# A change to a kernel

A Trainium2 kernel in Tile for eight cores. Each change is traced through the code before it is run; then its result is given, and at the end why.

## The inputs

From the reference program:

~~~python
kernel_name = 'mk_seq_preln_d1_jaxref_r8_dd4255'
~~~

The reference program's inputs, by name, type and shape, before any split over the cores:

~~~text
L0_attn_x: bfloat16 [2, 1024, 128]
L0_attn_nu_log: bfloat16 [64]
L0_attn_theta_log: bfloat16 [64]
L0_attn_gamma_log: bfloat16 [64]
L0_attn_B_re: bfloat16 [64, 128]
L0_attn_B_im: bfloat16 [64, 128]
L0_attn_C_re: bfloat16 [128, 64]
L0_attn_C_im: bfloat16 [128, 64]
L0_attn_D: bfloat16 [128, 128]
L0_ffn_Wr1: bfloat16 [128, 32]
L0_ffn_br1: bfloat16 [32]
L0_ffn_Wr2: bfloat16 [32, 8]
L0_ffn_br2: bfloat16 [8]
L0_ffn_Ws1: bfloat16 [128, 512]
L0_ffn_bs1: bfloat16 [512]
L0_ffn_Ws2: bfloat16 [512, 128]
L0_ffn_bs2: bfloat16 [128]
L0_ffn_We1: bfloat16 [8, 128, 512]
L0_ffn_be1: bfloat16 [8, 512]
L0_ffn_We2: bfloat16 [8, 512, 128]
L0_ffn_be2: bfloat16 [8, 128]
~~~

## The kernel

This version passes the check below.

~~~python
import math
import concourse.bass as bass
import concourse.tile as tile
from concourse import mybir
from concourse.libnrt import (
    PhysicalAddress,
    get_dma_mask_from_physical,
    logical_to_physical_core_id,
)
F32 = mybir.dt.float32
BF16 = mybir.dt.bfloat16
I32 = mybir.dt.int32
U32 = mybir.dt.uint32
AF = mybir.ActivationFunctionType
OP = mybir.AluOpType
ET = mybir.EngineType
N_ARMS = 512
CHUNK = 256
LN_EPS = 1e-5
def input_shard_spec():
    return {"L0_attn_x": ("core_a", ("core_b", "hbm"), None)}
def _phys(arm, rank):
    base = arm.logical - arm.logical % 8
    node = int(arm) // 128
    lg = base + rank
    return logical_to_physical_core_id(lg % 128, node & 1, trn_type="TRN2")
def _route(arm, rank):
    dst = PhysicalAddress.from_phys(_phys(arm, rank))
    mask = get_dma_mask_from_physical(arm.pa.phys % 128, dst.phys)
    return dst, mask
def _lowest(mask, n):
    out = 0
    for e in range(16):
        if mask >> e & 1 and n:
            out |= 1 << e
            n -= 1
    return out
def kernel(tc: tile.TileContext, ins: dict, outs: list) -> None:
    nc = tc.nc
    I = {k.replace("L0_attn_", "").replace("L0_ffn_", "f_"): v for k, v in ins.items()}
    out = outs[0]
    sb = tc.sbuf_pool(name="sb", bufs=1)
    ps = tc.psum_pool(name="ps", bufs=1)
    with sb as pool, ps as pp, nc.allow_low_precision(reason="bf16 activations"), \
            nc.allow_non_contiguous_dma(reason="small params"):
        _body(tc, nc, I, out, pool, pp)
def _body(tc, nc, I, out, pool, pp):
    groups = [list(range(8))]
    recv = [nc.dram_tensor(f"recv{h}", (7, 128, 128), BF16) for h in range(2)]
    gin = pool.tile([128, 3], BF16, name="gin")
    order = {ET.PE, ET.Activation, ET.DVE, ET.Pool, ET.SP}
    with tc.manual_schedule(engines=order):
        _work(tc, nc, I, out, pool, pp, recv, gin, groups)
def _work(tc, nc, I, out, pool, pp, recv, gin, groups):
    V, S, G, T, SP = nc.vector, nc.scalar, nc.gpsimd, nc.tensor, nc.sync
    E = 9
    def sbt(shape, dt, name):
        return pool.tile(shape, dt, name=name)
    def pst(shape, dt, tag):
        return pp.tile(shape, dt, name=tag, tag=tag, bufs={"A": 4, "B": 3, "D": 1}[tag])
    def spin(n):
        t = pst([128, 128], F32, "D")
        for _ in range(n):
            T.matmul(t[:], dz[:], dz[:], start=True, stop=True)
    lam = sbt([128, 3], BF16, "lam")
    x_sb = sbt([128, 2, 128], BF16, "x_sb")
    bcat = sbt([128, 128], BF16, "bcat")
    ccat = sbt([128, 192], BF16, "ccat")
    d_sb = sbt([128, 128], BF16, "d_sb")
    w1 = sbt([128, E, 512], BF16, "w1")
    w1t = sbt([128, E, 512], BF16, "w1t")
    w2 = sbt([128, E, 4, 128], BF16, "w2")
    wr1 = sbt([128, 32], BF16, "wr1")
    wr1t = sbt([128, 32], BF16, "wr1t")
    wr2 = sbt([33, 8], BF16, "wr2")
    b2 = sbt([E, 128], BF16, "b2")
    def dup(v):
        a = v[:]
        return bass.AP(a.tensor, a.offset, [[0, 2], [1, 64], [1, 1]])
    def row(v):
        return v[:].rearrange("(o i) -> o i", o=1)
    SP.dma_start(out=x_sb[:], in_=I["x"][0].rearrange("(h p) f -> p h f", p=128))
    SP.dma_start(out=lam[:, 0:1], in_=dup(I["theta_log"]))
    SP.dma_start(out=lam[:, 1:2], in_=dup(I["nu_log"]))
    SP.dma_start(out=bcat[0:64, :], in_=I["B_re"][:, :])
    SP.dma_start(out=bcat[64:128, :], in_=I["B_im"][:, :])
    SP.dma_start(out=lam[:, 2:3], in_=dup(I["gamma_log"]))
    SP.dma_start(out=ccat[:, 0:64], in_=I["C_re"][:, :])
    SP.dma_start(out=ccat[:, 64:128], in_=I["C_im"][:, :])
    SP.dma_start(out=d_sb[:], in_=I["D"][:, :])
    sched1 = (1, 2, 3, 0, 4, 5, 6, 7, 8)
    def load_w1(e, n=1):
        if e:
            SP.dma_start(out=w1[:, e:e + n, :], in_=I["f_We1"][e - 1:e - 1 + n].rearrange("e c i -> c e i"))
        else:
            SP.dma_start(out=w1[:, 0, :], in_=I["f_Ws1"][:, :])
    def load_w2(e, n=1):
        if e:
            SP.dma_start(out=w2[:, e:e + n],
                         in_=I["f_We2"][e - 1:e - 1 + n].rearrange("e (p b) c -> p e b c", b=4))
        else:
            SP.dma_start(out=w2[:, 0], in_=I["f_Ws2"].rearrange("(p b) c -> p b c", b=4))
    load_w1(1, 2)
    load_w1(3)
    load_w1(0)
    load_w1(4)
    load_w1(5)
    SP.dma_start(out=wr1[:], in_=I["f_Wr1"][:, :])
    SP.dma_start(out=wr1t[127:128, :], in_=row(I["f_br1"]))
    load_w1(6)
    SP.dma_start(out=w1t[127:128, 1:9, :], in_=I["f_be1"][:, :].rearrange("(o e) i -> o e i", o=1))
    SP.dma_start(out=w1t[127:128, 0, :], in_=row(I["f_bs1"]))
    SP.dma_start(out=wr2[0:32, :], in_=I["f_Wr2"][:, :])
    SP.dma_start(out=wr2[32:33, :], in_=row(I["f_br2"]))
    load_w1(7, 2)
    load_w2(1, 2)
    load_w2(3, 2)
    SP.dma_start(out=b2[0:8, :], in_=I["f_be2"][:, :])
    SP.dma_start(out=b2[8:9, :], in_=row(I["f_bs2"]))
    load_w2(0)
    load_w2(5, 2)
    load_w2(7, 2)
    for h in range(2):
        SP.dma_start(out=recv[h][:].rearrange("r m c -> r (m c)"),
                     in_=I["f_We1"][0:7, 0:32, :].rearrange("e p c -> e (p c)"))
    iq = sbt([128, 256], BF16, "iq")
    ident = iq[:, 0:128]
    proj = sbt([128, 128], BF16, "proj")
    cst = sbt([128, 8], F32, "cst")
    sg = sbt([128, 2], F32, "sg")
    zx = sbt([128, 256], BF16, "zx")
    r1 = sbt([33, 256], BF16, "r1")
    wgt = sbt([128, 2, 9], BF16, "wgt")
    stat = sbt([128, 2, 9], F32, "stat")
    stat2 = sbt([128, 2, 9], F32, "stat2")
    warm = sbt([128, 1], F32, "warm")
    dz = sbt([128, 128], BF16, "dz")
    V.memset(dz[:], 0.0)
    V.memset(cst[:, 0:1], math.pi / 2)
    S.activation(warm[:], cst[:, 0:1], AF.Silu)
    V.memset(iq[:], 0.0)
    V.memset(cst[:, 1:2], math.e)
    V.memset(cst[:, 2:3], math.exp(-1.0))
    V.memset(cst[:, 3:5], -0.5)
    V.memset(cst[:, 5:6], 256.0)
    V.memset(cst[:, 6:7], 0.0)
    V.memset(sg[:], -1.0)
    V.memset(sg[0:64, 0:1], 1.0)
    for st in (stat, stat2):
        V.memset(st[:, :, 6:9], 0.0)
        V.memset(st[:, :, 8:9], 128 * LN_EPS)
    V.memset(proj[:], 0.0)
    V.memset(gin[:], 0.0)
    V.memset(wgt[:], 1.0)
    V.memset(zx[:], 1.0)
    V.memset(r1[32:33, :], 1.0)
    def fill(dst, ncol, base, val):
        G.affine_select(out=dst, in_=dst, pattern=[[-1, ncol]], compare_op=OP.not_equal,
                        fill=val, base=base, channel_multiplier=1)
    tpos = sbt([128, 256], F32, "tpos")
    for arm in tc.SwitchCoreId([ET.Pool], n=N_ARMS):
        G.iota(tpos[:], pattern=[[1, 256]], base=CHUNK * (arm.logical % 4), channel_multiplier=0,
               allow_small_or_imprecise_dtypes=True)
    fill(ident, 128, 0, 1.0)
    fill(iq[:, 128:192], 64, -64, 1.0)
    fill(iq[:, 192:256], 64, 0, -1.0)
    fill(proj[:], 128, 0, 1.0)
    G.affine_select(out=proj[:], in_=proj[:], pattern=[[0, 128]], compare_op=OP.not_equal,
                    fill=-1.0, base=-127, channel_multiplier=1)
    tsc = sbt([128, 256], F32, "tsc")
    V.tensor_scalar(out=tsc[:], in0=tpos[:], scalar1=1.0 / (2 * math.pi), scalar2=None, op0=OP.mult)
    spin(30)
    par = sbt([128, 8], F32, "par")
    mv1 = sbt([128, 2, 2], F32, "mv1")
    rstd = sbt([128, 2], F32, "rstd")
    kint = sbt([128, 256], I32, "kint")
    frac = sbt([128, 2, 256], F32, "frac")
    cs = sbt([128, 2, 256], BF16, "cs")
    G.tensor_tensor(out=par[:, 0:1], in0=cst[:, 1:2], in1=lam[:, 0:1], op=OP.pow)
    for j in range(2):
        V.bn_stats(out=stat[:, j, 0:6], in_=x_sb[:, j])
    for j in range(2):
        V.bn_aggr(out=mv1[:, j], in_=stat[:, j])
    G.tensor_tensor(out=rstd[:], in0=mv1[:, :, 1], in1=cst[:, 3:5], op=OP.pow)
    V.tensor_scalar(out=kint[:], in0=tsc[:], scalar1=par[:, 0:1], scalar2=None, op0=OP.mult)
    V.scalar_tensor_tensor(out=frac[:, 1], in0=tsc[:], scalar=par[:, 0:1], in1=kint[:],
                           op0=OP.mult, op1=OP.subtract)
    G.tensor_tensor(out=par[:, 1:2], in0=cst[:, 1:2], in1=lam[:, 1:2], op=OP.pow)
    wT = pst([128, 256], F32, "B")
    T.matmul(wT[:], bcat[:], iq[:], start=True, stop=True)
    spin(5)
    bu = sbt([128, 2, 128], BF16, "bu")
    S.activation(cs[:, 1], frac[:, 1], AF.Sin, scale=2 * math.pi)
    S.activation(frac[:, 0], frac[:, 1], AF.Abs)
    S.copy(bu[:].rearrange("p k n -> p (k n)"), wT[:])
    G.tensor_tensor(out=par[:, 3:4], in0=cst[:, 2:3], in1=par[:, 1:2], op=OP.pow)
    xh = sbt([128, 2, 128], BF16, "xh")
    xT_ps = pst([128, 2, 128], BF16, "B")
    xT = sbt([128, 256], BF16, "xT")
    for j in range(2):
        V.tensor_scalar(out=xh[:, j], in0=x_sb[:, j], scalar1=mv1[:, j, 0:1], scalar2=rstd[:, j:j + 1],
                        op0=OP.subtract, op1=OP.mult)
        T.transpose(xT_ps[:, j], xh[:, j], ident)
    V.tensor_copy(out=xT[:], in_=xT_ps[:].rearrange("p h t -> p (h t)"))
    S.activation(cs[:, 0], frac[:, 0], AF.Sin, scale=-2 * math.pi, bias=cst[:, 0:1])
    uv = pst([128, 2, 256], F32, "A")
    spin(4)
    for k in (1, 0):
        T.matmul(uv[:, k], bu[:, k], xT[:], start=True, stop=True)
    V.tensor_copy(out=ccat[:, 128:192], in_=ccat[:, 0:64])
    G.tensor_tensor(out=par[:, 2:3], in0=cst[:, 1:2], in1=lam[:, 2:3], op=OP.pow)
    gam = sbt([128, 2], F32, "gam")
    G.tensor_tensor(out=gam[:], in0=sg[:], in1=par[:, 2:3].to_broadcast([128, 2]), op=OP.mult)
    G.tensor_tensor(out=par[:, 4:5], in0=par[:, 3:4], in1=cst[:, 5:6], op=OP.pow)
    iota8 = sbt([128, 2, 8], F32, "iota8")
    G.iota(iota8[:], pattern=[[0, 2], [1, 8]], base=0, channel_multiplier=0,
           allow_small_or_imprecise_dtypes=True)
    rpow = sbt([128, 256], BF16, "rpow")
    csr = sbt([128, 2, 256], BF16, "csr")
    rot = sbt([128, 2, 256], BF16, "rot")
    for k in (1, 0):
        V.tensor_tensor(out=rot[:, k], in0=uv[:, k], in1=cs[:, k], op=OP.mult)
    win = sbt([128, 256], BF16, "win")
    V.tensor_tensor(out=win[:], in0=rot[:, 0], in1=rot[:, 1], op=OP.add)
    gs = sbt([128, 256], BF16, "gs")
    V.tensor_tensor_scan(out=gs[:], data0=par[:, 3:4].to_broadcast([128, 256]), data1=win[:],
                         initial=0.0, op0=OP.mult, op1=OP.add)
    with tc.collective(replica_groups=groups, shared_outs=[gin[:]], sems=1, alternate_barrier_sems=True) as cc:
        for arm in tc.SwitchCoreId([ET.Pool], n=N_ARMS):
            rank = arm.logical % 8
            q = rank % 4
            if q == 3:
                cc.wait_entry_barrier(synchronizes=[gin[:]])
            for d in range(1, 4 - q):
                dst, mask = _route(arm, rank + d)
                cc.remote_dma(gin[:, 3 - d:4 - d], gs[:, 255:256], remote_sem=cc.sems[0],
                              pid=dst.pnc, routing_id=dst.rid, dma_engine_mask=_lowest(mask, 2))
            if q:
                cc.wait_inc(cc.sems[0], 2 * q, acquire=[gin[:]])
    cT = pst([128, 2, 128], BF16, "B")
    T.transpose(cT[:, 0], ccat[:, 0:128], ident)
    T.transpose(cT[:, 1], ccat[:, 64:192], ident)
    dTp = pst([128, 128], BF16, "B")
    T.transpose(dTp[:], d_sb[:], ident)
    kc = sbt([128, 2, 128], BF16, "kc")
    for k in range(2):
        S.activation(kc[:, k], cT[:, k], AF.Copy, scale=gam[:, k:k + 1])
    dT = sbt([128, 128], BF16, "dT")
    S.copy(dT[:], dTp[:])
    def fold(e, eng):
        wp = pst([128, 512], F32, "A")
        T.matmul(wp[:], proj[:], w1[:, e], start=True, stop=True)
        if eng is S:
            S.copy(w1t[0:127, e], wp[0:127])
        else:
            V.tensor_copy(out=w1t[0:127, e], in_=wp[0:127])
    for e in sched1[0:4]:
        fold(e, S)
    ypt = [pst([128, 128], F32, "B") for _ in range(2)]
    yp = [t[:] for t in ypt]
    pcs = sbt([128, 2, 256], BF16, "pcs")
    for k in range(2):
        V.tensor_tensor(out=pcs[:, k], in0=cs[:, k], in1=gs[:], op=OP.mult)
    V.tensor_tensor_scan(out=rpow[:], data0=par[:, 3:4].to_broadcast([128, 256]),
                         data1=cst[:, 6:7].to_broadcast([128, 256]),
                         initial=1.0, op0=OP.mult, op1=OP.add)
    for k in range(2):
        V.tensor_tensor(out=csr[:, k], in0=cs[:, k], in1=rpow[:], op=OP.mult)
    def toks(t, h):
        return t[:, h * 128:(h + 1) * 128]
    for j, y in enumerate(yp):
        T.matmul(y, ident, x_sb[:, j], start=True, stop=False)
        T.matmul(y, toks(xT[:], j), dT[:], start=False, stop=False)
        T.matmul(y, toks(pcs[:, 0], j), kc[:, 0], start=False, stop=False)
        T.matmul(y, toks(pcs[:, 1], j), kc[:, 1], start=False, stop=False)
    wr2h = sbt([33, 8], BF16, "wr2h")
    wrp = pst([128, 32], F32, "B")
    T.matmul(wrp[:], proj[:], wr1[:], start=True, stop=True)
    S.copy(wr1t[0:127, :], wrp[0:127, :])
    g0 = sbt([128, 3], F32, "g0")
    V.tensor_tensor_scan(out=g0[:], data0=par[:, 4:5].to_broadcast([128, 3]), data1=gin[:],
                         initial=0.0, op0=OP.mult, op1=OP.add)
    kg = sbt([128, 2, 128], BF16, "kg")
    for k in range(2):
        V.tensor_scalar(out=kg[:, k], in0=kc[:, k], scalar1=g0[:, 2:3], scalar2=None, op0=OP.mult)
        for j, y in enumerate(yp):
            T.matmul(y, toks(csr[:, k], j), kg[:, k], start=False, stop=(k == 1))
    fold(sched1[4], S)
    fold(sched1[5], S)
    mv2 = sbt([128, 2, 2], F32, "mv2")
    rs2 = sbt([128, 2], F32, "rs2")
    yc = sbt([128, 2, 128], BF16, "yc")
    xn = sbt([128, 2, 128], BF16, "xn")
    acc = sbt([128, 2, 128], F32, "acc")
    for h in range(2):
        V.bn_stats(out=stat2[:, h, 0:6], in_=yp[h])
    for h in range(2):
        V.bn_aggr(out=mv2[:, h], in_=stat2[:, h])
    G.tensor_tensor(out=rs2[:], in0=mv2[:, :, 1], in1=cst[:, 3:5], op=OP.pow)
    for e in (6, 7, 8):
        fold(e, S)
    spin(8)
    for h in range(2):
        V.tensor_scalar(out=yc[:, h], in0=yp[h], scalar1=mv2[:, h, 0:1], scalar2=None, op0=OP.subtract)
    V.tensor_scalar(out=wr2h[:], in0=wr2[:], scalar1=0.5, scalar2=None, op0=OP.mult)
    zp = [pst([128, 128], BF16, t) for t in "DA"]
    for h in range(2):
        V.tensor_scalar(out=xn[:, h], in0=yc[:, h], scalar1=rs2[:, h:h + 1], scalar2=None, op0=OP.mult)
        T.transpose(zp[h][:], xn[:, h], ident)
    for h in range(2):
        V.tensor_copy(out=zx[0:127, 128 * h:128 * h + 128], in_=zp[h][0:127, :])
    for h in range(2):
        S.copy(acc[:, h], yp[h])
    hss = {}
    def up_mm(e, g):
        hp = pst([128, 2, 256], F32, "A")
        for k in range(2):
            T.matmul(hp[:, k], w1t[:, e, 2 * g + k::4], zx[:], start=True, stop=True)
        return hp
    def up(e, g):
        up_act(e, g, up_mm(e, g))
    def up_act(e, g, hp):
        hs = pool.tile([128, 2, 256], BF16, name="hs", tag="hs", bufs=12)
        S.activation(hs[:], hp[:], AF.Silu)
        hss[e, g] = hs
    def down(e, h, o):
        for b in range(4):
            hs = hss[e, b // 2]
            T.matmul(o, hs[:, b % 2, h * 128:(h + 1) * 128], w2[:, e, b],
                     start=(b == 0), stop=(b == 3 and e > 0))
    w = sbt([128, 2, 8], F32, "w")
    res = [sbt([128, 128], BF16, f"res{h}") for h in range(2)]
    def combine(e, h, o):
        V.scalar_tensor_tensor(out=acc[:, h] if e < 8 else res[h][:], in0=o,
                               scalar=w[:, h, e - 1:e], in1=acc[:, h],
                               op0=OP.mult, op1=OP.add)
    rp = pst([32, 256], F32, "D")
    T.matmul(rp[:], wr1t[:], zx[:], start=True, stop=True)
    V.tensor_scalar(out=r1[0:32, :], in0=rp[:], scalar1=0.0, scalar2=None, op0=OP.max)
    up(1, 0)
    up(1, 1)
    u20 = up_mm(2, 0)
    lp = pst([128, 2, 8], F32, "D")
    for h in range(2):
        T.matmul(lp[:, h], r1[:, h * 128:(h + 1) * 128], wr2h[:], start=True, stop=True)
    rt = sbt([128, 2, 48], F32, "rt")
    m8, th, rc, eq0, eq1, sc = (rt[:, :, 8 * k:8 * k + 8] for k in range(6))
    idx = sbt([128, 2, 8], U32, "idx")
    idf = sbt([128, 2, 8], F32, "idf")
    wab = sbt([128, 2, 2, 8], F32, "wab")
    for h in range(2):
        V.max(out=m8[:, h], in_=lp[:, h])
    V.tensor_tensor(out=th, in0=m8[:, :, 0:1].to_broadcast([128, 2, 8]), in1=m8, op=OP.subtract)
    S.activation(th, th, AF.Tanh)
    up_act(2, 0, u20)
    for h in range(2):
        V.max_index(out=idx[:, h], in_max=m8[:, h], in_values=lp[:, h])
    V.tensor_copy(out=idf[:, :, 0:2], in_=idx[:, :, 0:2])
    for k, eq in enumerate((eq0, eq1)):
        V.tensor_tensor(out=eq, in0=iota8[:], in1=idf[:, :, k:k + 1].to_broadcast([128, 2, 8]),
                        op=OP.is_equal)
    V.tensor_scalar(out=th, in0=th, scalar1=1.0, scalar2=None, op0=OP.add)
    V.tensor_scalar(out=eq0, in0=eq0, scalar1=0.5, scalar2=None, op0=OP.mult)
    V.reciprocal(out=rc, in_=th)
    V.scalar_tensor_tensor(out=wab[:, 0], in0=eq1, scalar=0.5, in1=eq0, op0=OP.mult, op1=OP.add)
    V.tensor_reduce(out=sc[:, :, 0:1], in_=rc, axis=mybir.AxisListType.X, op=OP.add)
    V.scalar_tensor_tensor(out=wab[:, 1], in0=eq1, scalar=-0.5, in1=eq0, op0=OP.mult, op1=OP.add)
    V.tensor_scalar(out=sc[:, :, 1:2], in0=sc[:, :, 0:1], scalar1=-4.0, scalar2=16.0, op0=OP.mult, op1=OP.add)
    V.reciprocal(out=sc[:, :, 2:3], in_=sc[:, :, 1:2])
    V.scalar_tensor_tensor(out=sc[:, :, 3:4], in0=rc[:, :, 1:2], scalar=1.0, in1=sc[:, :, 2:3],
                           op0=OP.subtract, op1=OP.mult)
    obank = {}
    def down2(e):
        obank[e] = pst([128, 2, 128], F32, "B")
        for h in range(2):
            down(e, h, obank[e][:, h])
    def combine2(e):
        for h in range(2):
            combine(e, h, obank[e][:, h])
    up(2, 1)
    up(3, 0)
    up(3, 1)
    S.activation(sc[:, :, 4:5], sc[:, :, 3:4], AF.Tanh)
    for h in range(2):
        V.scalar_tensor_tensor(out=w[:, h], in0=wab[:, 1, h], scalar=sc[:, h, 4:5], in1=wab[:, 0, h],
                               op0=OP.mult, op1=OP.add)
    V.tensor_copy(out=wgt[:, :, 0:8], in_=w[:])
    down2(1)
    up(0, 0)
    up(0, 1)
    down2(2)
    combine2(1)
    up(4, 0)
    up(4, 1)
    down2(3)
    combine2(2)
    up(5, 0)
    up(5, 1)
    wts = sbt([9, 2, 128], BF16, "wts")
    wtp = pst([9, 2, 128], BF16, "D")
    for h in range(2):
        T.transpose(wtp[:, h], wgt[:, h, :], ident)
    V.tensor_copy(out=wts[:], in_=wtp[:])
    combine2(3)
    down2(4)
    combine2(4)
    up(6, 0)
    up(6, 1)
    o0 = pst([128, 2, 128], F32, "D")
    for h in range(2):
        down(0, h, o0[:, h])
        T.matmul(o0[:, h], wts[:, h], b2[:], start=False, stop=True)
    V.tensor_tensor(out=acc[:], in0=acc[:], in1=o0[:], op=OP.add)
    up(7, 0)
    up(7, 1)
    up(8, 0)
    down2(5)
    combine2(5)
    up(8, 1)
    with tc.collective(replica_groups=groups, shared_outs=[recv[0][:], recv[1][:]], sems=2, alternate_barrier_sems=True) as cc:
        def ship(h):
            for arm in tc.SwitchCoreId([ET.Pool], n=N_ARMS):
                rank = arm.logical % 8
                if rank:
                    dst, mask = _route(arm, 0)
                    if rank < 4:
                        mask &= ~_route(arm, 4)[1] if mask & ~_route(arm, 4)[1] else mask
                    cc.remote_dma(recv[h][rank - 1], res[h][:],
                                  remote_sem=cc.sems[h], pid=dst.pnc, routing_id=dst.rid,
                                  dma_engine_mask=_lowest(mask, 8))
                elif h:
                    cc.wait_entry_barrier(synchronizes=[recv[0][:], recv[1][:]])
                    for k in range(2):
                        cc.wait_inc(cc.sems[k], 7 * 8, acquire=[recv[k][:]])
        def own(h):
            S.dma_start(out=out[0, 128 * h:128 * h + 128, :], in_=res[h][:])
        tags = {(6, 0): "B", (7, 0): "B", (6, 1): "A", (8, 0): "B", (7, 1): "A", (8, 1): "A"}
        for (e, h), tag in tags.items():
            o = pst([128, 128], F32, tag)
            down(e, h, o[:])
            combine(e, h, o[:])
            if e == 8 and h == 0:
                ship(0)
            if e == 8:
                own(h)
        ship(1)
        for h in range(2):
            SP.dma_start(
                out=out.rearrange("b (q h m) c -> h (b q) (m c)", q=4, h=2)[h, 1:8],
                in_=recv[h][:].rearrange("r m c -> r (m c)"),
            )
~~~

## The check

Each version is built for the chip and then run in the instruction-level simulator with its race detector on. The run must end, and the outputs must be finite and agree with the reference within bounds. A version can fail by a data race, a semaphore race, a deadlock, NaN or inf, wrong values, a read of memory that it has not written, or a refusal by the build. The simulator fills memory that was never written with NaN and refuses most reads of bytes that still belong to an earlier tile. Tile gives a tile its slot at its first write; tiles of one tag take their slots in the order in which the code first writes them, while other ready work may be reordered; a deadlock over slots is found when the kernel is built. The race detector takes semaphore waits and drains, with what follows from them, as order. Queue order serves between TensorE's matmuls and transposes, except in the row-tile case below; on another engine it does not order a compute instruction's write after an earlier compute instruction's read, whatever the distance. It also counts as data races, when nothing orders them, two engines on one PSUM bank and 32-partition quadrant, reads included; two matmuls from different row tiles of one tiling mode into one bank and quadrant; and two Pool instructions in which different Q7 cores both read or both write the same 16 partitions, the cores being counted from each operand's start partition. A wait on an engine's compute instruction covers its earlier compute instructions. Most reads of SBUF or PSUM bytes last written under another tensor's name are refused, padding included.

## Change 1, to the kernel above

~~~diff
--- before.py
+++ after.py
@@ -46,7 +46,7 @@
         _body(tc, nc, I, out, pool, pp)
 def _body(tc, nc, I, out, pool, pp):
     groups = [list(range(8))]
-    recv = [nc.dram_tensor(f"recv{h}", (7, 128, 128), BF16) for h in range(2)]
+    recv = nc.dram_tensor("recv", (2, 8, 128, 128), BF16)
     gin = pool.tile([128, 3], BF16, name="gin")
     order = {ET.PE, ET.Activation, ET.DVE, ET.Pool, ET.SP}
     with tc.manual_schedule(engines=order):
@@ -85,9 +85,6 @@
     SP.dma_start(out=bcat[0:64, :], in_=I["B_re"][:, :])
     SP.dma_start(out=bcat[64:128, :], in_=I["B_im"][:, :])
     SP.dma_start(out=lam[:, 2:3], in_=dup(I["gamma_log"]))
-    SP.dma_start(out=ccat[:, 0:64], in_=I["C_re"][:, :])
-    SP.dma_start(out=ccat[:, 64:128], in_=I["C_im"][:, :])
-    SP.dma_start(out=d_sb[:], in_=I["D"][:, :])
     sched1 = (1, 2, 3, 0, 4, 5, 6, 7, 8)
     def load_w1(e, n=1):
         if e:
@@ -101,28 +98,28 @@
         else:
             SP.dma_start(out=w2[:, 0], in_=I["f_Ws2"].rearrange("(p b) c -> p b c", b=4))
     load_w1(1, 2)
-    load_w1(3)
+    SP.dma_start(out=ccat[:, 0:64], in_=I["C_re"][:, :])
+    SP.dma_start(out=ccat[:, 64:128], in_=I["C_im"][:, :])
+    load_w1(3, 2)
+    SP.dma_start(out=d_sb[:], in_=I["D"][:, :])
+    SP.dma_start(out=wr1[:], in_=I["f_Wr1"][:, :])
     load_w1(0)
-    load_w1(4)
-    load_w1(5)
-    SP.dma_start(out=wr1[:], in_=I["f_Wr1"][:, :])
     SP.dma_start(out=wr1t[127:128, :], in_=row(I["f_br1"]))
-    load_w1(6)
     SP.dma_start(out=w1t[127:128, 1:9, :], in_=I["f_be1"][:, :].rearrange("(o e) i -> o e i", o=1))
     SP.dma_start(out=w1t[127:128, 0, :], in_=row(I["f_bs1"]))
+    load_w1(5, 2)
+    load_w1(7, 2)
     SP.dma_start(out=wr2[0:32, :], in_=I["f_Wr2"][:, :])
     SP.dma_start(out=wr2[32:33, :], in_=row(I["f_br2"]))
-    load_w1(7, 2)
     load_w2(1, 2)
     load_w2(3, 2)
+    load_w2(0)
     SP.dma_start(out=b2[0:8, :], in_=I["f_be2"][:, :])
     SP.dma_start(out=b2[8:9, :], in_=row(I["f_bs2"]))
-    load_w2(0)
     load_w2(5, 2)
     load_w2(7, 2)
-    for h in range(2):
-        SP.dma_start(out=recv[h][:].rearrange("r m c -> r (m c)"),
-                     in_=I["f_We1"][0:7, 0:32, :].rearrange("e p c -> e (p c)"))
+    SP.dma_start(out=recv[:].rearrange("h r m c -> (h r) (m c)"),
+                 in_=I["f_We1"][0:4].rearrange("e (s p) i -> (e s) (p i)", s=4))
     iq = sbt([128, 256], BF16, "iq")
     ident = iq[:, 0:128]
     proj = sbt([128, 128], BF16, "proj")
@@ -188,7 +185,6 @@
     G.tensor_tensor(out=par[:, 1:2], in0=cst[:, 1:2], in1=lam[:, 1:2], op=OP.pow)
     wT = pst([128, 256], F32, "B")
     T.matmul(wT[:], bcat[:], iq[:], start=True, stop=True)
-    spin(5)
     bu = sbt([128, 2, 128], BF16, "bu")
     S.activation(cs[:, 1], frac[:, 1], AF.Sin, scale=2 * math.pi)
     S.activation(frac[:, 0], frac[:, 1], AF.Abs)
@@ -204,10 +200,11 @@
     V.tensor_copy(out=xT[:], in_=xT_ps[:].rearrange("p h t -> p (h t)"))
     S.activation(cs[:, 0], frac[:, 0], AF.Sin, scale=-2 * math.pi, bias=cst[:, 0:1])
     uv = pst([128, 2, 256], F32, "A")
-    spin(4)
     for k in (1, 0):
         T.matmul(uv[:, k], bu[:, k], xT[:], start=True, stop=True)
     V.tensor_copy(out=ccat[:, 128:192], in_=ccat[:, 0:64])
+    enter = tc.collective(replica_groups=groups, shared_outs=[gin[:]], sems=1, alternate_barrier_sems=True)
+    cc = enter.__enter__()
     G.tensor_tensor(out=par[:, 2:3], in0=cst[:, 1:2], in1=lam[:, 2:3], op=OP.pow)
     gam = sbt([128, 2], F32, "gam")
     G.tensor_tensor(out=gam[:], in0=sg[:], in1=par[:, 2:3].to_broadcast([128, 2]), op=OP.mult)
@@ -215,8 +212,15 @@
     iota8 = sbt([128, 2, 8], F32, "iota8")
     G.iota(iota8[:], pattern=[[0, 2], [1, 8]], base=0, channel_multiplier=0,
            allow_small_or_imprecise_dtypes=True)
-    rpow = sbt([128, 256], BF16, "rpow")
+    rpow = sbt([128, 256], F32, "rpow")
+    V.tensor_tensor_scan(out=rpow[:, 0:32], data0=par[:, 3:4].to_broadcast([128, 32]),
+                         data1=cst[:, 6:7].to_broadcast([128, 32]),
+                         initial=1.0, op0=OP.mult, op1=OP.add)
     csr = sbt([128, 2, 256], BF16, "csr")
+    for n in (32, 64, 128):
+        G.tensor_scalar(out=rpow[:, n:2 * n], in0=rpow[:, 0:n], scalar1=rpow[:, n - 1:n], scalar2=None, op0=OP.mult)
+    for k in range(2):
+        G.tensor_tensor(out=csr[:, k], in0=cs[:, k], in1=rpow[:], op=OP.mult)
     rot = sbt([128, 2, 256], BF16, "rot")
     for k in (1, 0):
         V.tensor_tensor(out=rot[:, k], in0=uv[:, k], in1=cs[:, k], op=OP.mult)
@@ -225,18 +229,18 @@
     gs = sbt([128, 256], BF16, "gs")
     V.tensor_tensor_scan(out=gs[:], data0=par[:, 3:4].to_broadcast([128, 256]), data1=win[:],
                          initial=0.0, op0=OP.mult, op1=OP.add)
-    with tc.collective(replica_groups=groups, shared_outs=[gin[:]], sems=1, alternate_barrier_sems=True) as cc:
-        for arm in tc.SwitchCoreId([ET.Pool], n=N_ARMS):
-            rank = arm.logical % 8
-            q = rank % 4
-            if q == 3:
-                cc.wait_entry_barrier(synchronizes=[gin[:]])
-            for d in range(1, 4 - q):
-                dst, mask = _route(arm, rank + d)
-                cc.remote_dma(gin[:, 3 - d:4 - d], gs[:, 255:256], remote_sem=cc.sems[0],
-                              pid=dst.pnc, routing_id=dst.rid, dma_engine_mask=_lowest(mask, 2))
-            if q:
-                cc.wait_inc(cc.sems[0], 2 * q, acquire=[gin[:]])
+    for arm in tc.SwitchCoreId([ET.Pool], n=N_ARMS):
+        rank = arm.logical % 8
+        q = rank % 4
+        if q == 3:
+            cc.wait_entry_barrier(synchronizes=[gin[:]])
+        for d in range(1, 4 - q):
+            dst, mask = _route(arm, rank + d)
+            cc.remote_dma(gin[:, 3 - d:4 - d], gs[:, 255:256], remote_sem=cc.sems[0],
+                          pid=dst.pnc, routing_id=dst.rid, dma_engine_mask=_lowest(mask, 2))
+        if q:
+            cc.wait_inc(cc.sems[0], 2 * q, acquire=[gin[:]])
+    enter.__exit__(None, None, None)
     cT = pst([128, 2, 128], BF16, "B")
     T.transpose(cT[:, 0], ccat[:, 0:128], ident)
     T.transpose(cT[:, 1], ccat[:, 64:192], ident)
@@ -261,11 +265,6 @@
     pcs = sbt([128, 2, 256], BF16, "pcs")
     for k in range(2):
         V.tensor_tensor(out=pcs[:, k], in0=cs[:, k], in1=gs[:], op=OP.mult)
-    V.tensor_tensor_scan(out=rpow[:], data0=par[:, 3:4].to_broadcast([128, 256]),
-                         data1=cst[:, 6:7].to_broadcast([128, 256]),
-                         initial=1.0, op0=OP.mult, op1=OP.add)
-    for k in range(2):
-        V.tensor_tensor(out=csr[:, k], in0=cs[:, k], in1=rpow[:], op=OP.mult)
     def toks(t, h):
         return t[:, h * 128:(h + 1) * 128]
     for j, y in enumerate(yp):
@@ -277,6 +276,8 @@
     wrp = pst([128, 32], F32, "B")
     T.matmul(wrp[:], proj[:], wr1[:], start=True, stop=True)
     S.copy(wr1t[0:127, :], wrp[0:127, :])
+    fold(sched1[4], S)
+    fold(sched1[5], S)
     g0 = sbt([128, 3], F32, "g0")
     V.tensor_tensor_scan(out=g0[:], data0=par[:, 4:5].to_broadcast([128, 3]), data1=gin[:],
                          initial=0.0, op0=OP.mult, op1=OP.add)
@@ -285,8 +286,6 @@
         V.tensor_scalar(out=kg[:, k], in0=kc[:, k], scalar1=g0[:, 2:3], scalar2=None, op0=OP.mult)
         for j, y in enumerate(yp):
             T.matmul(y, toks(csr[:, k], j), kg[:, k], start=False, stop=(k == 1))
-    fold(sched1[4], S)
-    fold(sched1[5], S)
     mv2 = sbt([128, 2, 2], F32, "mv2")
     rs2 = sbt([128, 2], F32, "rs2")
     yc = sbt([128, 2, 128], BF16, "yc")
@@ -297,13 +296,14 @@
     for h in range(2):
         V.bn_aggr(out=mv2[:, h], in_=stat2[:, h])
     G.tensor_tensor(out=rs2[:], in0=mv2[:, :, 1], in1=cst[:, 3:5], op=OP.pow)
-    for e in (6, 7, 8):
-        fold(e, S)
+    fold(6, S)
     spin(8)
+    fold(7, S)
+    fold(8, V)
     for h in range(2):
         V.tensor_scalar(out=yc[:, h], in0=yp[h], scalar1=mv2[:, h, 0:1], scalar2=None, op0=OP.subtract)
     V.tensor_scalar(out=wr2h[:], in0=wr2[:], scalar1=0.5, scalar2=None, op0=OP.mult)
-    zp = [pst([128, 128], BF16, t) for t in "DA"]
+    zp = [pst([128, 128], BF16, t) for t in "DB"]
     for h in range(2):
         V.tensor_scalar(out=xn[:, h], in0=yc[:, h], scalar1=rs2[:, h:h + 1], scalar2=None, op0=OP.mult)
         T.transpose(zp[h][:], xn[:, h], ident)
@@ -417,35 +417,28 @@
     down2(5)
     combine2(5)
     up(8, 1)
-    with tc.collective(replica_groups=groups, shared_outs=[recv[0][:], recv[1][:]], sems=2, alternate_barrier_sems=True) as cc:
-        def ship(h):
-            for arm in tc.SwitchCoreId([ET.Pool], n=N_ARMS):
-                rank = arm.logical % 8
-                if rank:
-                    dst, mask = _route(arm, 0)
-                    if rank < 4:
-                        mask &= ~_route(arm, 4)[1] if mask & ~_route(arm, 4)[1] else mask
-                    cc.remote_dma(recv[h][rank - 1], res[h][:],
-                                  remote_sem=cc.sems[h], pid=dst.pnc, routing_id=dst.rid,
-                                  dma_engine_mask=_lowest(mask, 8))
-                elif h:
-                    cc.wait_entry_barrier(synchronizes=[recv[0][:], recv[1][:]])
-                    for k in range(2):
-                        cc.wait_inc(cc.sems[k], 7 * 8, acquire=[recv[k][:]])
-        def own(h):
-            S.dma_start(out=out[0, 128 * h:128 * h + 128, :], in_=res[h][:])
-        tags = {(6, 0): "B", (7, 0): "B", (6, 1): "A", (8, 0): "B", (7, 1): "A", (8, 1): "A"}
-        for (e, h), tag in tags.items():
-            o = pst([128, 128], F32, tag)
-            down(e, h, o[:])
-            combine(e, h, o[:])
-            if e == 8 and h == 0:
-                ship(0)
-            if e == 8:
-                own(h)
-        ship(1)
+    tags = {(6, 0): "B", (7, 0): "B", (6, 1): "A", (8, 0): "B", (7, 1): "A", (8, 1): "A"}
+    for (e, h), tag in tags.items():
+        o = pst([128, 128], F32, tag)
+        down(e, h, o[:])
+        combine(e, h, o[:])
+    with tc.collective(replica_groups=groups, shared_outs=[recv[:]], sems=2, alternate_barrier_sems=True) as cc:
+        for arm in tc.SwitchCoreId([ET.Pool], n=N_ARMS):
+            if arm.logical % 8 == 0:
+                for h in range(2):
+                    cc.wait_inc(cc.sems[h], 8 * 8, acquire=[recv[h]])
         for h in range(2):
             SP.dma_start(
-                out=out.rearrange("b (q h m) c -> h (b q) (m c)", q=4, h=2)[h, 1:8],
-                in_=recv[h][:].rearrange("r m c -> r (m c)"),
+                out=out.rearrange("b (q h m) c -> h (b q) (m c)", q=4, h=2)[h],
+                in_=recv[h].rearrange("r m c -> r (m c)"),
             )
+        for arm in tc.SwitchCoreId([ET.Pool], n=N_ARMS):
+            rank = arm.logical % 8
+            dst, mask = _route(arm, 0)
+            if rank < 4:
+                far = _route(arm, 4)[1]
+                mask = mask & ~far or mask
+            for h in range(2):
+                cc.remote_dma(recv[h, rank], res[h][:],
+                              remote_sem=cc.sems[h], pid=dst.pnc, routing_id=dst.rid,
+                              dma_engine_mask=_lowest(mask, 8))
~~~

### Trace

1. The diff, in order.
 - `recv` becomes one DRAM tensor (2, 8, 128, 128).
 - The loads of `ccat`, `d_sb`, `wr1` move later on SP, and the w1/w2 loads are regrouped.
 - One DMA initialises `recv`.
 - `spin(5)` and `spin(4)` go (tag D).
 - The first collective is entered by hand earlier, and its Pool switch is unchanged.
 - `rpow` becomes F32: a 32-column scan on V, then three Pool doublings. `csr` moves to Pool.
 - Folds 4 and 5 move ahead of `g0`. Folds 6, 7, 8 are placed around `spin(8)`, with fold 8 evacuated by V.
 - `zp[1]` moves from tag A to tag B.
 - The last collective is rewritten: a Pool switch with waits, then the SP output DMAs, then a Pool switch with sends. Eight ranks now send, rank 0 included, and `wait_entry_barrier` is gone.

2. Loads. Calls `load_w1(1, 2)`, `(3, 2)`, `(0)`, `(5, 2)`, `(7, 2)` write experts 1-2, 3-4, 0, 5-6, 7-8: all nine. The w2 calls write 1-2, 3-4, 0, 5-6, 7-8. `ccat`, `d_sb`, `wr1` keep their names and full extents, and all are issued before their readers in the text. Nothing is left unwritten.

3. Initialisation of `recv`. The destination `"h r m c -> (h r) (m c)"` is 16 rows of 16384. The source `f_We1[0:4]` has 128 rows of 512 per expert, and s=4 leaves p=32, so 16 rows of 32*512 = 16384. The shapes agree and all 16 slots are written, so an output read on a non-zero rank finds written bytes.

4. `rpow`. The scan starts at 1.0 and multiplies by `par[:, 3:4]`, giving r at column 0 and r^32 at column 31. Trip n=32 writes columns 32:64 from 0:32 times column 31: r^33 to r^64. Trip 64 uses column 63 and writes 64:128. Trip 128 uses column 127 and writes 128:256, ending at r^256. Input and output ranges do not overlap in any trip. Does one Q7 core read another's partitions? Every operand starts at partition 0, so core k stays on 16k to 16k+15. `par[:, 3:4]` comes from an earlier Pool `pow`, and V reads it across engines under Tile's semaphores. All operands are in SBUF, which Pool can reach. `cs` is written by S earlier in the text. The values match the former full scan, with F32 storage in place of BF16.

5. First collective. `gin` is cleared by `V.memset(gin[:], 0.0)` before the entry. Pool work between the entry and the switch needs `cst`, `lam`, `par`, `sg`, `cs` and V's 32-column scan; none needs `gin` or a remote arrival. Rank q=1 waits for 2, q=2 for 4, q=3 for 6. Senders per receiver are q, each on two engines, so the counts are met. In this switch each core's sends precede its wait, and `gs` does not depend on any wait, so the chain closes.

6. PSUM tag B, three slots. First writes run wT, xT_ps, cT, dTp, ypt0, ypt1, wrp, zp[1]. Reusing slots as they come free: wT 0, xT_ps 1, cT 2, dTp 0, ypt0 1, ypt1 2, wrp 0, and zp[1] takes the slot that wrp leaves, 0. `S.copy(wr1t[0:127, :], ...)` releases wrp before zp[1] is needed, and nothing in that copy waits on zp. The yp tiles are released by `S.copy(acc[:, h], yp[h])`, ahead of `obank[1]`. Does this deadlock over slots? It does not.

7. PSUM tags A and D. Folds 4 and 5 now precede the kg matmuls; S evacuates them in order without needing `g0`. Fold 8's V copy follows `bn_aggr` and precedes `yc`; the PE matmul for fold 8 needs only a slot freed by S. `spin(8)` uses D, and zp[0] takes D after it on PE. No cycle here.

8. Last collective, counts. `for arm ... rank = arm.logical % 8` with no `if rank`, so ranks 0 to 7 each send `recv[h, rank]` to `_route(arm, 0)`, with `_lowest(mask, 8)`. The earlier code had seven senders and waited `7 * 8` = 56, eight per sender. Now `cc.wait_inc(cc.sems[h], 8 * 8, ...)` asks for 64 per semaphore, which is 8 from each of 8 ranks. The total agrees only if rank 0's own send is counted.

9. Last collective, order on Pool. The text has first the switch with `if arm.logical % 8 == 0: ... wait_inc`, then SP's DMAs, then the switch with `remote_dma`. `tc.manual_schedule(engines=order)` lists `ET.Pool`, so Pool keeps this text order. Can rank 0's send be issued before its wait? By hand on rank 0: Pool reaches h=0 and waits for `sems[0]` at 64. Ranks 1 to 7 skip the waits and send, adding 7*8 = 56. The missing 8 come from rank 0's `remote_dma(recv[0, 0], res[0][:])`, which stands after the wait on the same Pool queue. The page on DMA in the Trainium skill says a semaphore wait happens on the issuing sequencer before dispatch, so the send behind it is not issued. The semaphore stops at 56 and Pool on rank 0 waits for ever.

10. Does another line supply the eight? `sems[0]` has no other incrementer printed; SP's DMAs do not name it. Even were h=0 met, h=1 would need 64 likewise with rank 0's share behind it. The SP output DMAs acquire `recv[h]` through that wait, so rank 0's output also stops.

11. Remaining places. `out...[h]` is 8 rows of 16384, matching `recv[h]`. The dropped `wait_entry_barrier` on rank 0 raises the question whether peers' writes are ordered after the initialising DMA; how the collective's entry orders that is not printed, so no finding rests on it. The final folds write `res` before the sends, and Tile tracks that read.

12. Weighing. The unmet wait on rank 0 is certain on every schedule, since 56 is below 64 and the rest is behind the wait on an in-order queue. The entry-barrier question is only a possibility. The forecast is a hang at the last collective.

Verdict before the run: it deadlocks (chance of passing: 4 in 100).

### Result

The version passed the check.

## Why change 1 passed

A near version was refused by the build:

~~~text
ValueError: I-783: Engine Pool is invalid for TensorScalarPtr instruction. Must be DVE. A tensor_tensor_scan runs only on the Vector engine (DVE), and the compiler refuses the program. Use nc.vector.tensor_tensor_scan
~~~

From that version to this one:

~~~diff
--- before.py
+++ after.py
@@ -213,9 +213,11 @@
     G.iota(iota8[:], pattern=[[0, 2], [1, 8]], base=0, channel_multiplier=0,
            allow_small_or_imprecise_dtypes=True)
-    rpow = sbt([128, 256], BF16, "rpow")
+    rpow = sbt([128, 256], F32, "rpow")
+    V.tensor_tensor_scan(out=rpow[:, 0:32], data0=par[:, 3:4].to_broadcast([128, 32]),
+                         data1=cst[:, 6:7].to_broadcast([128, 32]),
+                         initial=1.0, op0=OP.mult, op1=OP.add)
     csr = sbt([128, 2, 256], BF16, "csr")
-    G.tensor_tensor_scan(out=rpow[:], data0=par[:, 3:4].to_broadcast([128, 256]),
-                         data1=cst[:, 6:7].to_broadcast([128, 256]),
-                         initial=1.0, op0=OP.mult, op1=OP.add)
+    for n in (32, 64, 128):
+        G.tensor_scalar(out=rpow[:, n:2 * n], in0=rpow[:, 0:n], scalar1=rpow[:, n - 1:n], scalar2=None, op0=OP.mult)
     for k in range(2):
         G.tensor_tensor(out=csr[:, k], in0=cs[:, k], in1=rpow[:], op=OP.mult)
~~~

The place most likely to break is the last collective, where `cc.wait_inc(cc.sems[h], 8 * 8, acquire=[recv[h]])` stands before the sends in the text. By the settled rule from the tools' source, a default `wait_inc` only declares a coming count. It holds no engine; this core's later accesses to `recv[h]` wait. Those are SP's output DMAs, so Pool on rank 0 goes on to its own sends. Eight ranks at eight engines each give 64 per semaphore, rank 0's share included, and the output DMAs then run.

The near version's message covers other lines: `G.tensor_tensor_scan(out=rpow[:], ...)` on Pool. The message states the rule: the scan runs only on DVE. Here `V.tensor_tensor_scan` fills `rpow[:, 0:32]`, and three `G.tensor_scalar` doublings fill 32:256, each reading only columns already written. The column `rpow[:, n - 1:n]` holds r^n, so the powers run from r to r^256. All of it lies in SBUF, which Pool can reach, and the two `csr` products may stay on Pool.

On a chip. No chip run of this version is shown, and a pass in the simulator leaves that open.

The trace in hindsight. Step 9 went wrong. It took "Pool reaches h=0 and waits for `sems[0]` at 64" as an executed Pool wait that holds the `remote_dma` behind it, and used the DMA page's sentence on issuing sequencers to support that. The sentence concerns semaphore waits before dispatch; it does not make `wait_inc` such a wait. The call has `acquire=[recv[h]]` and no `block_collective=True`, so it binds later accesses to `recv[h]` and holds no engine. That argument shows what waits: the SP copies. Steps 10 and 12 inherit the error: nothing stops at 56, the output copies are not stranded, and the "unmet wait on rank 0" that step 12 calls certain does not exist.

Step 8's total of 64 is right. Step 5's remark that sends precede the wait is true but was not needed. Step 6's list of slots and its conclusion hold: S evacuates wrp before its last reads of the yp tiles, `S.copy(acc[:, h], yp[h])`, so the slot that wrp leaves is the first one free for zp[1]. Two smaller slips did not affect the forecast. Step 1 says that the load of `wr1` moves later, but it moves earlier, from after `load_w1(5)` to before `load_w1(0)`. Step 11 says that the final folds write `res`, but the `combine` calls for expert 8 write it; `fold` writes `w1t`.

To carry over. When a collective's wait is moved ahead of its own core's send, check whether the wait is blocking or binds later accesses to the buffers in `acquire=` before calling it a deadlock. When a scan is moved between engines, check that the engine runs it.
